# A change to a kernel

A Trainium2 kernel in raw Bass. Each change is traced through the code before it is run; then its result is given, and at the end why.

## The inputs

From the reference program:

~~~python
kernel_name = 'mk_macaron_d2_jaxref_r8_bc55f7'
~~~

The reference program's inputs, by name, type and shape:

~~~text
L0_attn_x: float32 [8, 512, 128]
L0_attn_Wq: float32 [1024, 128]
L0_attn_Wk: float32 [1024, 128]
L0_attn_Wv: float32 [1024, 128]
L0_attn_Wo: float32 [128, 1024]
L0_attn_bo: float32 [128]
L0_ffn_w_gate: float32 [352, 128]
L0_ffn_w_up: float32 [352, 128]
L0_ffn_w_down: float32 [128, 352]
L1_attn_w_qkv: float32 [6, 128, 384]
L1_attn_w_out: float32 [6, 128, 128]
L1_attn_b_out: float32 [6, 128]
L1_attn_gamma: float32 [6, 128]
L1_attn_beta: float32 [6, 128]
L1_ffn_Wg: float32 [8, 128]
L1_ffn_W1: float32 [8, 256, 128]
L1_ffn_W2: float32 [8, 256, 128]
L1_ffn_W3: float32 [8, 128, 256]
~~~

## The kernel

This version passes the check below. Parts that the changes do not touch are left out, as marked.

~~~python
from contextlib import ExitStack
import concourse.bass as bass
from concourse import mybir
F32 = mybir.dt.float32
I32 = mybir.dt.int32
F16 = mybir.dt.float16
BF16 = mybir.dt.bfloat16
ALU = mybir.AluOpType
ACT = mybir.ActivationFunctionType
AX = mybir.AxisListType
ds = bass.ds
P = 128
NB = 8
TPB = 4
SEQ = TPB * P
NT = NB * TPB
HEADS, DH = 16, 64
# ... lines 18 to 21 left out
BLK = 16
E = 8
EH = 256
DEPTH = 6
REGION = NT * P + P
NTILES = 2 * NT + 8
DUMP = NTILES * P
ROW = 144
LN_EPS = 1e-5
SM_EPS = 1e-10
W_ATTN = 64.0
# ... lines 33 to 39 left out
    def __init__(self, eng, sem, base=0):
        self.eng, self.sem, self.base, self.n = eng, sem, base, 0
    def link(self, ins):
        self.n += 1
        ins.then_inc(self.sem, 1)
        self.eng.wait_ge(self.sem, self.base + self.n)
LN_LINKS = 15
FP4_LINKS = 8
def ln_stats(nc, ch, src, w, summed=False):
# ... lines 49 to 54 left out
    var, y, s, mean, gap = (w[x][:, 0:n] for x in ("var", "rstd", "tmp", "mean", "gap"))
    v.tensor_tensor(mean, even[:, :, 1], odd[:, :, 1], ALU.add)
    v.tensor_tensor(gap, even[:, :, 1], odd[:, :, 1], ALU.subtract)
    ch.link(v.scalar_tensor_tensor(out=s, in0=even[:, :, 2], scalar=P * LN_EPS, in1=odd[:, :, 2], op0=ALU.add, op1=ALU.add))
    v.tensor_scalar(mean, mean, 0.5, None, ALU.mult)
    ch.link(v.scalar_tensor_tensor(out=gap, in0=gap, scalar=0.25, in1=gap, op0=ALU.mult, op1=ALU.mult))
    ch.link(v.scalar_tensor_tensor(out=var, in0=s, scalar=1.0 / P, in1=gap, op0=ALU.mult, op1=ALU.add))
# ... lines 62 to 64 left out
        ch.link(v.scalar_tensor_tensor(out=s, in0=s, scalar=-0.5, in1=var, op0=ALU.mult, op1=ALU.mult))
        ch.link(v.scalar_tensor_tensor(out=y, in0=s, scalar=1.5, in1=y, op0=ALU.add, op1=ALU.mult))
def ln_rstd_on_pool(nc, ch, w):
    p = nc.gpsimd
    even, odd = w["stats"][:, :, 0:3], w["stats"][:, :, 3:6]
    var, y, s, mean, gap = (w[x][:] for x in ("var", "rstd", "tmp", "mean", "gap"))
# ... lines 71 to 83 left out
        last = p.tensor_tensor(y, y, s, ALU.mult)
        ch.link(last)
def ln_apply(nc, src, dst, w, first=0):
    for t in range(src.shape[1]):
        c = slice(first + t, first + t + 1)
        last = nc.vector.tensor_scalar(dst[:, t, :], src[:, t, :], w["mean"][:, c], w["rstd"][:, c], ALU.subtract, ALU.mult)
    return last
def layer_norm(nc, ch, src, dst, w, summed=False):
    ln_stats(nc, ch, src, w, summed)
    ch.link(ln_apply(nc, src, dst, w))
def fp4_grid(nc, ch, src, q, scale, w):
# ... lines 95 to 99 left out
    wide = lambda a: a.unsqueeze(2).to_broadcast([P, nb, BLK])
    ch.link(nc.vector.tensor_reduce(amax, blk(src), AX.X, ALU.max, apply_absolute_value=True))
# ... lines 102 to 120 left out
    ch.link(nc.vector.scalar_tensor_tensor(out=ratio, in0=square, scalar=FLOOR, in1=ratio, op0=ALU.add, op1=ALU.add))
# ... lines 122 to 126 left out
def ln_scratch(sb, tag, n=TPB):
    return {"stats": sb(f"{tag}_stats", [P, n, 6]), **{x: sb(f"{tag}_{x}", [P, n]) for x in ("mean", "gap", "var", "rstd", "tmp")}}
GATE_BATCHES = 2
GATE_TILES = GATE_BATCHES * TPB
GATE_CHUNKS = NT // GATE_TILES
def gate_store(s, split_weights):
    wide = [P, GATE_TILES, E]
    store = {n: s.sb(f"gate_{n}", wide) for n in ("rest", "key", "is1", "is2", "at1", "at2", "place")}
    store.update({n: s.sb(f"gate_{n}", [P, GATE_TILES]) for n in ("v1", "v2", "k1", "ex", "p1", "shift")})
    store["chosen"] = [s.sb(f"gate_chosen{i}", wide, F16) for i in range(2)]
    store["xTb"] = [split_weights[:, i, :] for i in range(2)]
    store["logits"] = s.sb("gate_logits", [P, NT, E])
    store["before"], store["here"] = s.sb("gate_before", [P, GATE_CHUNKS + 1, E], F16), s.sb("gate_here", [P, E])
# ... lines 140 to 145 stand in the diff
    return slice(c * GATE_TILES, (c + 1) * GATE_TILES)
def gate_constants(nc, pool, gate, rows, first, last):
    p = nc.gpsimd
    p.memset(gate["earlier"][:], 1.0)
    p.memset(gate["ones"][:], 1.0)
    p.memset(gate["before"][:, 0, :], 0.0)
    for k in range(2):
        p.memset(rows[k][:, :, P:ROW], 0.0)
# ... lines 154 to 157 left out
                    pattern=[[1, P]], channel_multiplier=-1)
# ... lines 159 to 167 stand in the diff
    ch.link(nc.gpsimd.tensor_tensor(gate["shift"][:], w["mean"][:], w["rstd"][:], ALU.mult))
# ... lines 169 to 177 stand in the diff
    return last
def gate_logits(nc, mem, out, b):
    for t in range(TPB):
        last = nc.tensor.matmul(out[:, t * E:(t + 1) * E], mem["gate"]["xTb"][b % 2][:, t * P:(t + 1) * P], mem["wgT"][:], start=True,
                                stop=True)
    return last
def gate_pick(nc, ch, mem, src, value, onehot):
    v, gate = nc.vector, mem["gate"]
    wide = [P, GATE_TILES, E]
    bc = lambda a: a.unsqueeze(2).to_broadcast(wide)
# ... lines 188 to 192 left out
def gate_first_choice(nc, ch, mem, lg):
    gate_pick(nc, ch, mem, lg, mem["gate"]["v1"], mem["gate"]["is1"])
def gate_second_choice(nc, ch, mem, lg):
    v, gate = nc.vector, mem["gate"]
    ch.link(v.scalar_tensor_tensor(out=gate["rest"][:], in0=gate["is1"][:], scalar=-3e38, in1=lg, op0=ALU.mult, op1=ALU.add))
    gate_pick(nc, ch, mem, gate["rest"][:], gate["v2"], gate["is2"])
    return v.tensor_tensor(gate["v2"][:], gate["v2"][:], gate["v1"][:], ALU.subtract)
def gate_chosen(nc, gate, c):
    return nc.vector.tensor_tensor(gate["chosen"][c % 2][:], gate["is1"][:], gate["is2"][:], ALU.add)
def gate_count(nc, ch, gate, c):
    ch.link(nc.vector.tensor_reduce(gate["here"][:], gate["chosen"][c % 2][:].rearrange("p t e -> p e t"), AX.X, ALU.add))
    return nc.vector.tensor_tensor(gate["before"][:, c + 1, :], gate["before"][:, c, :], gate["here"][:], ALU.add)
def gate_weights(nc, ch, gate, rows, c):
    v, own = nc.vector, gate_rows(c)
    ch.link(v.tensor_scalar(gate["p1"][:], gate["ex"][:], 1.0, None, ALU.add))
    ch.link(v.reciprocal(rows[0][:, own, P + 1:P + 2].rearrange("p t o -> p (t o)"), gate["p1"][:]))
    v.tensor_tensor(rows[1][:, own, P + 1], gate["ex"][:], rows[0][:, own, P + 1], ALU.mult)
def gate_places(nc, gate, out, c):
    sel, n = gate["chosen"][c % 2], GATE_TILES * E
    nc.tensor.matmul(out[:, 0:n], gate["earlier"][:], sel[:].rearrange("p t e -> p (t e)"), start=True, stop=False, skip_group_check=True)
    nc.tensor.matmul(out[:, 0:n].rearrange("p (t e) -> p t e", e=E), gate["ones"][:],
                     gate["before"][:, c, :].unsqueeze(1).to_broadcast([P, GATE_TILES, E]), start=False, stop=False, skip_group_check=True)
    for t in range(GATE_TILES - 1):
        later = GATE_TILES - 1 - t
        last = nc.tensor.matmul(out[:, (t + 1) * E:n].rearrange("p (t e) -> p t e", e=E), gate["ones"][:],
                                sel[:, t, :].unsqueeze(1).to_broadcast([P, later, E]), start=False, stop=(t == GATE_TILES - 2),
                                skip_group_check=True)
    return last
def gate_slots(nc, ch, gate, ranks, c):
    v = nc.vector
    wide = [P, GATE_TILES, E]
    ch.link(v.tensor_tensor(gate["place"][:], ranks.rearrange("p (t e) -> p t e", e=E),
                            gate["step"][:, 0:E].unsqueeze(1).to_broadcast(wide), ALU.add))
    v.tensor_tensor(gate["at1"][:], gate["is1"][:], gate["place"][:], ALU.mult)
    ch.link(v.tensor_tensor(gate["at2"][:], gate["is2"][:], gate["place"][:], ALU.mult))
    v.tensor_reduce(gate["slot_f"][:, 0, :], gate["at1"][:], AX.X, ALU.add)
    ch.link(v.tensor_reduce(gate["slot_f"][:, 1, :], gate["at2"][:], AX.X, ALU.add))
    return v.tensor_copy(gate["slot"][:, :, gate_rows(c)], gate["slot_f"][:])
class Scope:
    def __init__(self, nc, ctx, tag):
        self.nc, self.ctx, self.tag, self.sems = nc, ctx, tag, []
    def sb(self, name, shape, dt=F32):
        return self.ctx.enter_context(self.nc.sbuf_tensor(f"{self.tag}_{name}", shape, dt))
    def bank(self, name, n=1):
        shape = [P, 512] if n == 1 else [P, n, 512]
        return self.ctx.enter_context(self.nc.psum_tensor(f"{self.tag}_{name}", shape, F32))
    def sem(self, name):
        self.sems.append(self.ctx.enter_context(self.nc.semaphore(f"{self.tag}_{name}")))
        return self.sems[-1]
def clear_spent(sp, mem):
    for sem in mem["spent"]:
        sp.sem_clear(sem)
def load_stage(nc, mem, dram):
    with ExitStack() as ctx:
# ... lines 247 to 255 left out
        zeroed, loaded, chain, q_done, dq_done, turned = (
            s.sem(n) for n in ("zeroed", "loaded", "chain", "q_done", "dq_done", "turned"))
        REST = INTER - 2 * P
        with nc.Block() as block:
# ... lines 260 to 282 left out
            def _(pool):
                ident = mem["ident"]
                nc.gpsimd.memset(ident[:], 0.0).then_inc(dq_done, 1)
# ... lines 286 to 294 left out
            def _(dve):
# ... lines 296 to 302 left out
                nc.vector.sem_inc(q_done, 1)
                fp4_grid(nc, ch, wd[:], q_d[:], sc_d[:], w)
                nc.vector.sem_inc(q_done, 1)
# ... lines 306 to 313 left out
                        last = nc.tensor.transpose(banks[i][:, j * P:(j + 1) * P], src[:, j * P:(j + 1) * P], mem["ident"][:])
                    last.then_inc(turned, 1)
        mem["spent"] = s.sems
def ffn_stage(nc, mem, tag, splits=(), w_loaded=None, dram=None, ahead=None, gate=None):
    UT = 2
    SIZES = (2, 4, 4, 4, 2)
    FIRST = (0, 2, 6, 10, 14)
    GROUPS = len(SIZES)
# ... lines 322 to 326 left out
    halves_before = [sum(halves[:g]) for g in range(GROUPS)]
# ... lines 328 to 336 left out
    with ExitStack() as ctx:
# ... lines 338 to 340 left out
        shift = s.sb("shift", [P, NT])
        called = s.sb("called", [P, 1])
# ... lines 343 to 355 left out
        hq = [s.sb(f"hq{i}", [P, UT, INTER_PAD]) for i in range(2)]
        hqT = [s.sb(f"hqT{i}", [P, UT, INTER_PAD]) for i in range(2)]
        gated, up, turn_h = (s.bank(n, UT) for n in ("gate", "up", "turn_h"))
        turn_x, down = s.bank("turn_x"), s.bank("down")
        (chain, known, centred, xn_done, xr_done, xs_done, xg_done, xq_done, x_turned, xqT_ready) = (s.sem(n) for n in (
            "chain", "known", "centred", "xn_done", "xr_done", "xs_done", "xg_done", "xq_done", "x_turned", "xqT_ready"))
        (gu_done, silu_done, h_done, hr_done, hs_done, hg_done, hq_done, h_turned, hqT_ready, down_done, added, padded, w_scaled,
         w_hi) = (s.sem(n) for n in ("gu_done", "silu_done", "h_done", "hr_done", "hs_done", "hg_done", "hq_done", "h_turned",
                                     "hqT_ready", "down_done", "added", "padded", "w_scaled", "w_hi"))
# ... lines 365 to 375 stand in the diff
                clear_spent(sp, mem)
                if dram is None:
                    return
                sp.dma_start(mem["w12T"][:, :, 0:EH], dram["w1T"]).then_inc(mem["moe_w_loaded"], 16)
                sp.dma_start(mem["w12T"][:, :, EH:2 * EH], dram["w2T"]).then_inc(mem["moe_w_loaded"], 16)
                sp.dma_start(mem["w3T"][:], dram["w3T"].rearrange("e (j p) d -> p e j d", p=P)).then_inc(mem["moe_w_loaded"], 16)
                sp.dma_start(mem["wgT"][:], dram["wgT"]).then_inc(mem["moe_w_loaded"], 16)
# ... lines 383 to 387 left out
                sp.dma_start(mem["boutb"][:], dram["b_out"].to_broadcast([P, DEPTH, P])).then_inc(mem["l1_w_loaded"], 16)
            @block.vector
            def _(dve):
# ... lines 391 to 419 left out
                def stats(first, last):
                    dve.wait_ge(added, last)
                    for t in range(first * UT, last * UT):
                        done = v.bn_stats(mem["x_stats"][:, t, :], mem["x"][:, t, :])
                    return done
                ln_stats(nc, ch, mem["x"][:], lnw, True)
                v.tensor_scalar(shift[:], lnw["mean"][:], -1.0, None, ALU.mult).then_inc(known, 1)
# ... lines 427 to 436 left out
                counted = 0
                for n in range(UNITS):
# ... lines 439 to 441 left out
                    v.sem_inc(h_done, 1)
# ... lines 443 to 450 left out
                    elif n in ratio_at:
# ... lines 452 to 463 stand in the diff
                    add(n)
# ... lines 465 to 483 stand in the diff
                nc.gpsimd.memset(hq[1][:, :, INTER:INTER_PAD], 0.0).then_inc(padded, 1)
                def x_rescale(g, j):
                    pool.wait_ge(xg_done, g + 1 - READY)
                    if g > READY:
                        pool.wait_ge(x_turned, halves_before[g])
# ... lines 489 to 494 left out
                gate_chain = Chain(pool, gate_links)
                if gate:
                    gate_constants(nc, pool, gate, rows, gate_first, gate_set)
                for n in range(UNITS):
# ... lines 499 to 507 left out
                    nc.gpsimd.tensor_tensor(
                        hq[i][:, :, 0:INTER].rearrange("p t (b k) -> p t b k", k=BLK),
# ... lines 510 to 519 stand in the diff
                        pool.wait_ge(w_hi, k + 1)
                        nc.gpsimd.tensor_tensor(lo, src, hi, ALU.subtract)
            @block.scalar
            def _(act):
                def silu_gate(n):
                    act.wait_ge(gu_done, n + 1)
                    nc.scalar.activation(silu[:], gated[:, :, 0:INTER], ACT.Silu).then_inc(silu_done, 1)
                def h_squares(n):
                    act.wait_ge(hr_done, n + 1)
                    nc.scalar.activation(h_square[:], h_ratio[:], ACT.Square, scale=CURVE).then_inc(hs_done, 1)
                def x_squares(g):
                    act.wait_ge(xr_done, g + 1 - READY)
                    n = SIZES[g] * UT * P
                    nc.scalar.activation(x_square[:, 0:n], x_ratio[:, 0:n], ACT.Square, scale=CURVE).then_inc(xs_done, 1)
                def h_out(n):
                    act.wait_ge(h_turned, n + 1)
                    nc.scalar.copy(hqT[n % 2][:], turn_h[:, :, 0:INTER_PAD]).then_inc(hqT_ready, 1)
                def x_out(g, j):
                    act.wait_ge(x_turned, halves_before[g] + j + 1)
                    nc.scalar.copy(xqT[g % 2][:, j * HALF:(j + 1) * HALF], turn_x[:]).then_inc(xqT_ready, 1)
                def norm(g, first, last):
# ... lines 541 to 543 left out
                    for k in range(first, min(last, 2 * n)):
                        c = start + k % n
                        if k < n:
                            done = nc.scalar.activation(xn[:, k, :], mem["x"][:, c, :], ACT.Identity, bias=shift[:, c:c + 1])
                            if k == n - 1:
                                done.then_inc(centred, 1)
                                act.wait_ge(centred, g - 1)
                        else:
                            done = nc.scalar.activation(xn[:, k - n, :], xn[:, k - n, :], ACT.Identity, scale=lnw["rstd"][:, c:c + 1])
                            if k == 2 * n - 1:
                                done.then_inc(xn_done, 1)
# ... lines 555 to 566 left out
                for n in range(UNITS):
# ... lines 568 to 585 left out
                    if 0 <= k < len(splits):
                        src, hi, lo, scale = splits[k]
                        if phase == 0:
                            if k == 0:
                                act.wait_ge(*w_loaded)
                            nc.scalar.mul(src, src, scale).then_inc(w_scaled, 1)
# ... lines 592 to 610 stand in the diff
            def _(pe):
                def gate_up(n):
                    g = group_of[n]
                    u = n - FIRST[g]
                    if u % 2 == 0:
                        pe.wait_ge(xqT_ready, halves_before[g] + u // 2 + 1)
                    for t in range(UT):
                        lhs = xqT[g % 2][:, (u * UT + t) * P:(u * UT + t + 1) * P]
# ... lines 619 to 621 left out
                def turn(g, j):
                    if g < READY:
                        pe.wait_ge(mem["ahead_done"], 3)
                    else:
# ... lines 626 to 631 stand in the diff
                    last.then_inc(x_turned, 1)
                def turn_units(n):
# ... lines 634 to 637 left out
                    for t in range(UT):
                        for j in range(3):
                            last = nc.tensor.transpose(turn_h[:, t, j * P:(j + 1) * P], hq[i][:, t, j * P:(j + 1) * P],
                                                       mem["ident"][:])
                    last.then_inc(h_turned, 1)
                def way_down(n):
# ... lines 644 to 646 left out
                    for t in range(UT):
                        for j in range(3):
# ... lines 649 to 654 stand in the diff
                for n in range(UNITS):
                    if n + 1 < UNITS:
                        pe.wait_ge(h_done, n + 1)
                        gate_up(n + 1)
                    if n:
# ... lines 660 to 686 stand in the diff
        s = Scope(nc, ctx, tag)
        lnw = ln_scratch(s.sb, "ln", NT)
        if summed:
            lnw["stats"] = mem["x_stats"]
# ... lines 691 to 693 left out
        shift = s.sb("shift", [P, NT])
        chain, known, xn_dve, xn_act, t_done, x_hi, x_lo = (s.sem(n) for n in (
            "chain", "known", "xn_dve", "xn_act", "t_done", "x_hi", "x_lo"))
        cols = lambda b: slice(b * SEQ, (b + 1) * SEQ)
        with nc.Block() as block:
# ... lines 699 to 724 left out
            def _(act):
                def high(b):
                    act.wait_ge(t_done, b + 1)
                    nc.scalar.copy(mem["xT"][:, 0, cols(b)], turned[b % RING][:]).then_inc(x_hi, 1)
                act.wait_ge(known, 1)
                for b in range(NB):
                    if b >= RING:
                        act.wait_ge(t_done, b - RING + 1)
                    for t in (1, 3):
                        c = b * TPB + t
                        last = nc.scalar.activation(xn[b % RING][:, t, :], mem["x"][:, c, :], ACT.Identity, bias=shift[:, c:c + 1],
                                                    scale=lnw["rstd"][:, c:c + 1])
# ... lines 737 to 748 left out
                        last = nc.tensor.transpose(turned[b % RING][:, t * P:(t + 1) * P], xn[b % RING][:, t, :], mem["ident"][:])
                    last.then_inc(t_done, 1)
        mem["spent"] = s.sems
def attn_stage(nc, mem, tag, splits=(), ahead=None):
    with ExitStack() as ctx:
# ... lines 754 to 758 left out
        QUAD = P // 4
# ... lines 760 to 771 left out
        ones = mem["spare"][:, 0:QUAD]
# ... lines 773 to 784 left out
        pv, sums, proj, out = (s.bank(n) for n in ("pv", "sums", "proj", "out"))
# ... lines 786 to 797 left out
        with nc.Block() as block:
# ... lines 799 to 812 left out
            def _(pool):
# ... lines 814 to 818 left out
                for g in range(PAIRS_ALL):
# ... lines 820 to 822 left out
                    for kt in range(1, TPB):
                        for head in range(2):
                            acc = psum[g % 2][:, head, :]
                            before = pT[g % 2][:, head, 0, :] if kt == 1 else acc
# ... lines 827 to 829 left out
                            done = nc.gpsimd.tensor_tensor(acc, before, pT[g % 2][:, head, kt, :], ALU.add)
# ... lines 831 to 836 left out
                    if phase == 0 and 0 <= k < len(splits):
                        src, hi, lo, scale = splits[k]
# ... lines 839 to 935 left out
                nc.vector.tensor_tensor(own[:], mem["ident"][:, 0:TPB], mem["ident"][:, DH:DH + TPB], ALU.add)\
# ... lines 937 to 962 left out
            def _(act):
# ... lines 964 to 995 left out
                def early(g):
# ... lines 997 to 1007 left out
                    if b is not None:
                        act.wait_ge(early_centred, b + 1)
                        for t in range(TPB):
                            c = b * TPB + t
                            done = nc.scalar.activation(early_xn[:, t, :], early_xn[:, t, :], ACT.Identity, scale=early_ln["rstd"][:, c:c + 1])
# ... lines 1013 to 1046 left out
            def _(pe):
                XY = [(0, 0), (0, 1), (1, 0)]
                def scores(g, qt):
# ... lines 1050 to 1053 left out
                    for head in range(2):
                        rows = halves[head]
# ... lines 1056 to 1063 left out
                    nc.tensor.transpose(max_bank, nmax[:], mem["ident"][:]).then_inc(m_done, 1)
                def scores_turned(g, kt):
# ... lines 1066 to 1069 left out
                    for n, (k_of, q_of) in enumerate(((high_of, high_of), (high_of, low_of), (low_of, high_of))):
                        for head in range(2):
                            if n == 0 and (g or kt):
                                pe.wait_ge(exp_done, 8 * g + 2 * kt + head - 1)
                            rows = halves[head]
                            nc.tensor.matmul(turned[head][:], k_of[1][k][rows, tile], q_of[0][k][rows, :], start=(n == 0), stop=False)
                def less_maximum(g, kt):
                    if kt == 0:
                        pe.wait_ge(m_out, g + 1)
                    for head in range(2):
                        rows = halves[head]
# ... lines 1081 to 1142 left out
                for g in PERIODS:
                    for kt in range(TPB):
# ... lines 1145 to 1166 left out
                        elif kt == 3:
                            if live(g - 1):
                                values(g - 1, 3)
                            if live(g):
                                project(g, 2)
# ... lines 1172 to 1181 stand in the diff
    DESTS = 5
    GROUPS = NTILES // TPB
    PAIRS_ALL = NTILES // 2
    with ExitStack() as ctx:
        s = Scope(nc, ctx, tag)
        lnw = ln_scratch(s.sb, "ln", NT)
        if summed:
# ... lines 1189 to 1195 stand in the diff
        reach, first = s.sb("reach", [1, NTILES, E]), s.sb("first", [1, NTILES, E])
        of, since, cap = s.sb("of", [1, NTILES]), s.sb("since", [1, NTILES]), s.sb("cap", [1, 1])
        tile_expert, tile_row = s.sb("tile_expert", [1, NTILES], I32), s.sb("tile_row", [1, NTILES], I32)
        xin = [s.sb(f"xin{i}", [P, TPB, ROW]) for i in range(RING)]
        x16 = [s.sb(f"x16_{i}", [P, 2, SEQ], F16) for i in range(2)]
# ... lines 1201 to 1211 left out
        (chain, consts, xn_done, t_done, x_out, l_done, l_out, copied, gap_done, ex_done, sel_done, rank_done, slot_done,
         summed_up, counted, count_out, padded, scattered) = (s.sem(n) for n in (
             "chain", "consts", "xn_done", "t_done", "x_out", "l_done", "l_out", "copied", "gap_done", "ex_done",
             "sel_done", "rank_done", "slot_done", "summed_up", "counted", "count_out", "padded", "scattered"))
        x_turned, x_hi, x_lo, hid_done, silu_done, g_done, g_turned, g_hi, g_lo, y_done, y_half, y_out, dest_done, added, both = (
            s.sem(n) for n in ("x_turned", "x_hi", "x_lo", "hid_done", "silu_done", "g_done", "g_turned", "g_hi", "g_lo",
                               "y_done", "y_half", "y_out", "dest_done", "added", "both"))
        x_in = [s.sem(f"x_in{i}") for i in range(RING)]
        scat = [s.sem(f"scat{i}") for i in range(YS)]
        y_loaded = [s.sem(f"y_loaded{b}") for b in range(NB)]
        dram_rows, dram_y = mem["dram_rows"], mem["dram_y"]
# ... lines 1223 to 1225 left out
        with nc.Block() as block:
            @block.sync
            def _(sp):
                clear_spent(sp, mem)
                sp.wait_ge(count_out, 1)
                for e in range(E):
                    n = sp.value_load(count_i[0:1, e:e + 1], min_val=0, max_val=NT * P)
                    sp.dma_start(dram_rows[ds(n + e * REGION, P), :], pad[:]).then_inc(padded, 16)
                n = sp.value_load(count_i[0:1, E - 1:E], min_val=0, max_val=NT * P)
                sp.dma_start(dram_rows[ds(n + ((E - 1) * REGION + P), P), :], pad[:]).then_inc(padded, 16)
                def rows_of(n):
                    _, found = nc.values_load_multi_w_load_instructions(tile_row[0:1, n * TPB:(n + 1) * TPB], engines=[mybir.EngineType.SP],
                                                                        min_val=0, max_val=E * REGION, skip_runtime_bounds_check_because="the table is made on the chip within these bounds")
# ... lines 1239 to 1245 stand in the diff
                        sp.wait_ge(x_turned, n - RING + 1)
                        sp.wait_ge(dest_done, n - RING + 1)
                    found = ahead.pop(0)
                    for t in range(TPB):
                        sp.dma_start(xin[n % RING][:, t, :], dram_rows[ds(found[t], P), :]).then_inc(x_in[n % RING], 16)
                    if n + 2 < GROUPS:
                        ahead.append(rows_of(n + 2))
# ... lines 1253 to 1255 left out
                for b in range(NB):
                    for k in range(2):
                        sp.dma_start(rows[k][:, tiles(b), 0:P], by_token[:, b, k, :, :]).then_inc(y_loaded[b], 16)
# ... lines 1259 to 1263 left out
            @block.gpsimd
            def _(pool):
# ... lines 1266 to 1274 stand in the diff
                nc.gpsimd.memset(pad[:], 0.0)
                nc.gpsimd.iota(dump[:], pattern=[[P, NTILES]], base=0, channel_multiplier=1).then_inc(consts, 1)
                for c in range(DONE, CHUNKS):
                    pool.wait_ge(slot_done, c - DONE + 1)
                    pool.wait_ge(copied, CB * (c - DONE + 1))
                    send(c)
# ... lines 1281 to 1287 left out
            def _(dve):
                ch = Chain(dve, chain)
                v = nc.vector
                def gate_of(c):
# ... lines 1292 to 1294 left out
                    gate_second_choice(nc, ch, mem, logits[:, gate_rows(c), :]).then_inc(gap_done, 1)
                    if n >= 2:
                        dve.wait_ge(rank_done, n - 1)
                    gate_chosen(nc, gate, c).then_inc(sel_done, 1)
                    dve.wait_ge(sel_done, n + 1)
                    gate_count(nc, ch, gate, c).then_inc(summed_up, 1)
# ... lines 1301 to 1303 left out
                    gate_slots(nc, ch, gate, rank_bank[c % 2][:, 0:GATE_TILES * E], c).then_inc(slot_done, 1)
# ... lines 1305 to 1340 left out
                dve.wait_ge(counted, 1)
# ... lines 1342 to 1465 left out
                        last = nc.tensor.transpose(xb[:, t * P:(t + 1) * P], xin[n % RING][:, t, 0:P], mem["ident"][:])
# ... lines 1467 to 1531 left out
                        last = nc.tensor.matmul(whole, mem["ident"][:], rows[k][:, tiles(b), 0:P], start=(k == 0), stop=(k == 1))
                    last.then_inc(both, 1)
        mem["spent"] = s.sems
def linear_attn_stage(nc, mem, tag):
    with ExitStack() as ctx:
# ... lines 1537 to 1560 left out
        gate, rows = mem["gate"], mem["rows"]
# ... lines 1562 to 1565 left out
        with nc.Block() as block:
# ... lines 1567 to 1639 left out
            def _(pool):
# ... lines 1641 to 1663 left out
                for b in range(GATE_BATCHES):
                    normed = rows[0][:, batch(b), 0:P]
                    wide = lambda n: gate["ln"][n][:, batch(b)].unsqueeze(2).to_broadcast([P, TPB, P])
                    links.link(nc.gpsimd.tensor_tensor(normed, mem["x"][:, batch(b), :], wide("mean"), ALU.subtract))
                    nc.gpsimd.tensor_tensor(normed, normed, wide("rstd"), ALU.mult).then_inc(gate_xn, 1)
            @block.scalar
            def _(act):
                act.wait_ge(mem["l1_w_loaded"], 16 * 6)
                for s in SLOTS:
# ... lines 1673 to 1675 left out
                    if live(s + 1):
                        l = (s + 1) // NB
                        act.wait_ge(th_done, s + 2)
                        nc.scalar.activation(hT[(s + 1) % 6][:], th[:], ACT.Identity, bias=mem["betaT"][:, l:l + 1],
                                             scale=mem["gammaT"][:, l:l + 1]).then_inc(hT_done, 1)
# ... lines 1681 to 1709 left out
            def _(pe):
                mm = nc.tensor.matmul
                pe.wait_ge(mem["l1_w_loaded"], 16 * 6)
                for s in SLOTS:
# ... lines 1714 to 1724 left out
                            last = nc.tensor.transpose(th[:, tiles[t]], xn[(s + 1) % 4][:, t, :], mem["ident"][:])
# ... lines 1726 to 1744 left out
                            last = nc.tensor.transpose(etb[:, tiles[t]], eq[(s - 1) % 2][:, tiles[t]], mem["ident"][:])
# ... lines 1746 to 1752 left out
                    if STEPS + 1 <= s < STEPS + 3:
                        b = s - STEPS - 1
                        pe.wait_ge(gate_xn, b + 1)
                        pe.wait_ge(hT_done, STEPS)
                        pe.wait_ge(eq_done, STEPS)
                        gate_turn(nc, mem, (th, qb[0])[b], b).then_inc(gate_t, 1)
# ... lines 1759 to 1765 left out
                pe.wait_ge(gate_x, GATE_BATCHES)
                gate_logits(nc, mem, qb[1], 0)
                gate_logits(nc, mem, qb[1][:, TPB * E:], 1).then_inc(gate_l, 1)
                pe.wait_ge(ek_done, STEPS)
                pe.wait_ge(gate_sel, 1)
                gate_places(nc, gate, kb, 0).then_inc(gate_rank, 1)
# ... lines 1772 to 1785 left out
def macaron_kernel(nc, dram, out, stages):
    with ExitStack() as ctx:
        s = Scope(nc, ctx, "m")
        row_store = [s.sb("rows0", [P, NT, ROW]), s.sb("rows1", [P, 6 * HEADS * DH])]
        first_use = row_store[0][:].rearrange("p t c -> p (t c)")
        mem = {
            "x": s.sb("x", [P, NT, P]), "ident": s.sb("ident", [P, P]),
            "rank": s.sb("rank", [P, E]), "x_stats": s.sb("x_stats", [P, NT, 6]),
            "wguT": s.sb("wguT", [P, 2 * INTER]), "wdT": s.sb("wdT", [P, INTER_PAD]),
            "woT": s.sb("woT", [P, PAIRS, P]), "wo16": s.sb("wo16", [P, 2, PAIRS, P], F16), "bo": s.sb("bo", [P, P]),
            "w12T": s.sb("w12T", [P, E, 2 * EH]), "w12_16": s.sb("w12_16", [P, 2, E, 2 * EH], F16),
# ... lines 1797 to 1803 stand in the diff
            "w_attn": row_store[1][:, 0:3 * HEADS * DH].rearrange("p (i n) -> p i n", i=3),
            "w_attn16": row_store[1][:, 3 * HEADS * DH:].bitcast(F16).rearrange("p (i a n) -> p i a n", i=3, a=2),
            "spare": first_use[:, NT * P:],
            "rows": [row_store[0][:], row_store[1][:, 0:NT * ROW].rearrange("p (t c) -> p t c", c=ROW)],
            "dram_rows": nc.dram_tensor("by_expert", [E * REGION + P, ROW], F32, kind="Internal").ap(),
            "dram_y_all": nc.dram_tensor("by_token", [DUMP + 2 * NT * P, P], F32, kind="Internal").ap(),
        }
        mem["dram_y"] = mem["dram_y_all"][DUMP:DUMP + 2 * NT * P, :]
# ... lines 1812 to 1819 left out
        def second_ffn():
            mem["gate"] = gate_store(s, mem["w12T"])
            ffn_stage(nc, mem, "f1", ahead=mem["ahead"], gate=mem["gate"])
        run = {
# ... lines 1824 to 1830 stand in the diff
        }
        for name in stages:
            run[name]()
STAGES = ("load", "ffn0", "norm0", "attn", "ffn1", "moe0", "lin", "moe1", "finish")
# ... lines 1835 to 1859 left out
~~~

## The check

Each version is built for the chip and then run in the instruction-level simulator with its race detector on. The run must end, and the outputs must be finite and agree with the reference within bounds. A version can fail by a data race, a semaphore race, a deadlock, NaN or inf, wrong values, a read of memory that it has not written, or a refusal by the build. The simulator fills memory that was never written with NaN and refuses most reads of bytes that still belong to an earlier tile. The race detector takes semaphore waits and drains, with what follows from them, as order. Queue order serves between TensorE's matmuls and transposes, except in the row-tile case below; on another engine it does not order a compute instruction's write after an earlier compute instruction's read, whatever the distance. It also counts as data races, when nothing orders them, two engines on one PSUM bank and 32-partition quadrant, reads included; two matmuls from different row tiles of one tiling mode into one bank and quadrant; and two Pool instructions in which different Q7 cores both read or both write the same 16 partitions, the cores being counted from each operand's start partition. A wait on an engine's compute instruction covers its earlier compute instructions. Most reads of SBUF or PSUM bytes last written under another tensor's name are refused, padding included.

## Change 1, to the kernel above

~~~diff
--- before.py
+++ after.py
@@ -140,6 +140,8 @@
     store["slot"], store["slot_f"] = s.sb("gate_slot", [P, 2, NT], I32), s.sb("gate_slot_f", [P, 2, GATE_TILES])
     store["earlier"], store["ones"] = s.sb("gate_earlier", [P, P], F16), s.sb("gate_ones", [P, P], F16)
     store["step_i"], store["step"] = s.sb("gate_step_i", [P, E + NTILES], I32), s.sb("gate_step", [P, E + NTILES])
+    store["at"] = s.sb("gate_at", [P, 2, GATE_TILES, E])
+    store["four"], store["two"] = s.sb("gate_four", [P, 2, GATE_TILES, 4]), s.sb("gate_two", [P, 2, GATE_TILES, 2])
     store["ln"] = ln_scratch(s.sb, "gate_ln", GATE_TILES)
     return store
 def gate_rows(c):
@@ -159,9 +161,9 @@
     for k in range(2):
         p.iota(rows[k].bitcast(I32)[:, :, P:P + 1], pattern=[[P, NT], [1, 1]], base=DUMP + k * NT * P, channel_multiplier=1)
     p.tensor_copy(gate["step"][:], gate["step_i"][:]).then_inc(last, 1)
-def gate_rstd(nc, ch, gate, x_stats):
+def gate_rstd(nc, ch, gate, x_stats, c=0):
     w = dict(gate["ln"])
-    w["stats"] = x_stats[:, gate_rows(0), :]
+    w["stats"] = x_stats[:, gate_rows(c), :]
     ln_rstd_on_pool(nc, ch, w)
 def gate_shift(nc, ch, gate):
     w = gate["ln"]
@@ -169,9 +171,30 @@
     return nc.gpsimd.tensor_scalar(gate["shift"][:], gate["shift"][:], -1.0, 0.0, ALU.mult, ALU.add)
 def gate_norm(nc, gate, x, rows, b):
     for t in range(b * TPB, (b + 1) * TPB):
-        last = nc.scalar.activation(rows[0][:, t, 0:P], x[:, t, :], ACT.Identity, bias=gate["shift"][:, t:t + 1],
-                                    scale=gate["ln"]["rstd"][:, t:t + 1])
+        c = t % GATE_TILES
+        last = nc.scalar.activation(rows[0][:, t, 0:P], x[:, t, :], ACT.Identity, bias=gate["shift"][:, c:c + 1],
+                                    scale=gate["ln"]["rstd"][:, c:c + 1])
     return last
+def fold_on_pool(nc, ch, src, wide, narrow, out, op):
+    p = nc.gpsimd
+    ch.link(p.tensor_tensor(wide, src[..., 0:4], src[..., 4:8], op))
+    ch.link(p.tensor_tensor(narrow, wide[..., 0:2], wide[..., 2:4], op))
+    return p.tensor_tensor(out, narrow[..., 0:1], narrow[..., 1:2], op)
+def pool_count(nc, ch, gate, c):
+    by_expert = gate["chosen"][c % 2][:].rearrange("p t e -> p e t")
+    ch.link(fold_on_pool(nc, ch, by_expert, gate["four"][:, 0], gate["two"][:, 0], gate["here"][:].unsqueeze(2), ALU.add))
+    return nc.gpsimd.tensor_tensor(gate["before"][:, c + 1, :], gate["before"][:, c, :], gate["here"][:], ALU.add)
+def pool_slots(nc, ch, gate, c):
+    p = nc.gpsimd
+    wide = [P, GATE_TILES, E]
+    ch.link(p.tensor_tensor(gate["place"][:], gate["place"][:], gate["step"][:, 0:E].unsqueeze(1).to_broadcast(wide), ALU.add))
+    p.tensor_tensor(gate["at"][:, 0], gate["is1"][:], gate["place"][:], ALU.mult)
+    ch.link(p.tensor_tensor(gate["at"][:, 1], gate["is2"][:], gate["place"][:], ALU.mult))
+    ch.link(fold_on_pool(nc, ch, gate["at"], gate["four"][:], gate["two"][:], gate["slot_f"][:].unsqueeze(3), ALU.add))
+    return p.tensor_copy(gate["slot"][:, :, gate_rows(c)], gate["slot_f"][:])
+def send_row(nc, mem, t, k):
+    return nc.gpsimd.indirect_dma_start(mem["dram_rows"], bass.IndirectOffsetOnAxis(mem["gate"]["slot"][:, k, t:t + 1], 0),
+                                        mem["rows"][k][:, t, :], None)
 def gate_turn(nc, mem, out, b):
     for t in range(TPB):
         last = nc.tensor.transpose(out[:, t * P:(t + 1) * P], mem["rows"][0][:, b * TPB + t, 0:P], mem["ident"][:])
@@ -365,11 +388,16 @@
         (gate_first, gate_set, gate_links, gate_stats, gate_known, gate_xn, gate_t, gate_x, gate_l, gate_gap, gate_ex,
          gate_sel, gate_sum, gate_rank) = (s.sem(f"gate_{n}") for n in (
              "first", "set", "links", "stats", "known", "xn", "t", "x", "l", "gap", "ex", "sel", "sum", "rank"))
+        own_out, own_gap, own_ex, own_sel, own_sum, own_rank, own_ranked, own_weights, own_slots = (s.sem(f"own_{n}") for n in (
+            "out", "gap", "ex", "sel", "sum", "rank", "ranked", "weights", "slots"))
         rows = mem["rows"]
         turned_logits = turn_x[:, 0:GATE_TILES * E].rearrange("p (t e) -> p t e", e=E)
-        STATS_AT = 8
-        NORM_AT = 10
-        TURN_AT = FIRST[GROUPS - 1] - 1
+        STATS_AT = (8, 12)
+        NORM_AT = {9: 0, 10: 1, 13: 2, 14: 3}
+        TURN_AT = {10: 0, 11: 1, 14: 2, 15: 3}
+        CHOOSE_AT, SLOTS_AT = 12, 13
+        SEND_AT = {SLOTS_AT + 1: range(0, 4), SLOTS_AT + 2: range(4, 2 * GATE_TILES)}
+        ranks_bank = down[:, UT * P:UT * P + GATE_TILES * E]
         with nc.Block() as block:
             @block.sync
             def _(sp):
@@ -452,12 +480,24 @@
                         x_ratios(ratio_at[n])
                     elif n in rounded_at:
                         x_round(rounded_at[n])
-                    elif gate and n == STATS_AT:
-                        stats(counted, GATE_TILES // UT).then_inc(gate_stats, 1)
-                        counted = GATE_TILES // UT
+                    elif gate and n in STATS_AT:
+                        upto = (STATS_AT.index(n) + 1) * (GATE_TILES // UT)
+                        stats(counted, upto).then_inc(gate_stats, 1)
+                        counted = upto
                     elif n >= 4:
                         stats(counted, min(counted + 2, n - 3))
                         counted = min(counted + 2, n - 3)
+                    if gate and n == CHOOSE_AT:
+                        lg = gate["logits"][:, gate_rows(0), :]
+                        dve.wait_ge(own_out, 1)
+                        gate_first_choice(nc, ch, mem, lg)
+                        gate_second_choice(nc, ch, mem, lg).then_inc(own_gap, 1)
+                        gate_chosen(nc, gate, 0).then_inc(own_sel, 1)
+                    elif gate and n == SLOTS_AT + 1:
+                        dve.wait_ge(own_ex, 1)
+                        dve.wait_ge(gate_set, 1)
+                        gate_weights(nc, ch, gate, rows, 0)
+                        v.sem_inc(own_weights, 1)
                     dve.wait_ge(hs_done, n + 1)
                     fp4_round(nc, ch, h_ratio[:], h_square[:], hg[i][:]).then_inc(hg_done, 1)
                 for n in range(UNITS - 3, UNITS):
@@ -465,19 +505,20 @@
                     stats(counted, n + 1)
                     counted = n + 1
                     if gate and n == UNITS - 3:
-                        dve.wait_ge(gate_l, 1)
+                        dve.wait_ge(gate_l, 2)
+                        dve.wait_ge(own_slots, 1)
                         gate_first_choice(nc, ch, mem, turned_logits)
                     elif gate and n == UNITS - 2:
                         gate_second_choice(nc, ch, mem, turned_logits).then_inc(gate_gap, 1)
-                        gate_chosen(nc, gate, 0).then_inc(gate_sel, 1)
-                        dve.wait_ge(gate_sel, 1)
-                        gate_count(nc, ch, gate, 0).then_inc(gate_sum, 1)
+                        gate_chosen(nc, gate, 1).then_inc(gate_sel, 1)
                 if gate:
+                    dve.wait_ge(gate_sel, 1)
+                    dve.wait_ge(own_sum, 1)
+                    gate_count(nc, ch, gate, 1).then_inc(gate_sum, 1)
                     dve.wait_ge(gate_ex, 1)
-                    dve.wait_ge(gate_set, 1)
-                    gate_weights(nc, ch, gate, rows, 0)
+                    gate_weights(nc, ch, gate, rows, 1)
                     dve.wait_ge(gate_rank, 1)
-                    gate_slots(nc, ch, gate, turn_x[:, SEQ // 2:SEQ // 2 + GATE_TILES * E], 0)
+                    gate_slots(nc, ch, gate, turn_x[:, SEQ // 2:SEQ // 2 + GATE_TILES * E], 1)
             @block.gpsimd
             def _(pool):
                 nc.gpsimd.memset(hq[0][:, :, INTER:INTER_PAD], 0.0).then_inc(padded, 1)
@@ -510,10 +551,26 @@
                         hg[i][:].rearrange("p (t b k) -> p t b k", t=UT, k=BLK),
                         hsc[i][:].rearrange("p (t b) -> p t b", t=UT).unsqueeze(3)
                         .to_broadcast([P, UT, INTER // BLK, BLK]), ALU.mult).then_inc(hq_done, 1)
-                    if gate and n == STATS_AT:
+                    if gate and n == STATS_AT[0]:
                         pool.wait_ge(gate_stats, 1)
                         gate_rstd(nc, gate_chain, gate, mem["x_stats"])
                         gate_shift(nc, gate_chain, gate).then_inc(gate_known, 1)
+                    elif gate and n == STATS_AT[1]:
+                        pool.wait_ge(gate_stats, 2)
+                        pool.wait_ge(gate_xn, GATE_BATCHES)
+                        gate_rstd(nc, gate_chain, gate, mem["x_stats"], 1)
+                        gate_shift(nc, gate_chain, gate).then_inc(gate_known, 1)
+                    elif gate and n == SLOTS_AT:
+                        pool.wait_ge(own_sel, 1)
+                        pool_count(nc, gate_chain, gate, 0).then_inc(own_sum, 1)
+                        pool.wait_ge(own_ranked, 1)
+                        pool_slots(nc, gate_chain, gate, 0).then_inc(own_slots, 1)
+                    if gate and n in SEND_AT:
+                        pool.wait_ge(own_slots, 1)
+                        pool.wait_ge(own_weights, 1)
+                        pool.wait_ge(own_out, 2)
+                        for m in SEND_AT[n]:
+                            send_row(nc, mem, m // 2, m % 2).then_inc(mem["rows_sent"], 16)
                     k, phase = divmod(n - SPLITS_FROM, 2)
                     if phase == 1 and 0 <= k < len(splits):
                         src, hi, lo, scale = splits[k]
@@ -592,19 +649,30 @@
                         else:
                             act.wait_ge(w_scaled, k + 1)
                             nc.scalar.copy(hi, src).then_inc(w_hi, 1)
-                    if gate and NORM_AT <= n < NORM_AT + GATE_BATCHES:
-                        act.wait_ge(gate_known, 1)
+                    if gate and n in NORM_AT:
+                        act.wait_ge(gate_known, 1 + NORM_AT[n] // GATE_BATCHES)
                         act.wait_ge(gate_set, 1)
-                        gate_norm(nc, gate, mem["x"], rows, n - NORM_AT).then_inc(gate_xn, 1)
-                    if gate and n == NORM_AT + GATE_BATCHES:
+                        gate_norm(nc, gate, mem["x"], rows, NORM_AT[n]).then_inc(gate_xn, 1)
+                    if gate and n in TURN_AT:
+                        b = TURN_AT[n]
+                        act.wait_ge(gate_t, b + 1)
+                        nc.scalar.copy(gate["xTb"][b % 2][:], turn_x[:]).then_inc(gate_x, 1)
+                    if gate and n == CHOOSE_AT - 1:
+                        act.wait_ge(gate_l, 1)
+                        nc.scalar.copy(gate["logits"][:, gate_rows(0), :], turned_logits).then_inc(own_out, 1)
+                    elif gate and n == CHOOSE_AT:
                         act.wait_ge(gate_xn, GATE_BATCHES)
-                        nc.scalar.copy(rows[1][:, gate_rows(0), 0:P], rows[0][:, gate_rows(0), 0:P])
-                    if gate and TURN_AT <= n < TURN_AT + GATE_BATCHES:
-                        b = n - TURN_AT
-                        act.wait_ge(gate_t, b + 1)
-                        nc.scalar.copy(gate["xTb"][b][:], turn_x[:]).then_inc(gate_x, 1)
+                        nc.scalar.copy(rows[1][:, gate_rows(0), 0:P], rows[0][:, gate_rows(0), 0:P]).then_inc(own_out, 1)
+                        act.wait_ge(own_rank, 1)
+                        nc.scalar.copy(gate["place"][:], ranks_bank.rearrange("p (t e) -> p t e", e=E)).then_inc(own_ranked, 1)
+                    elif gate and n == SLOTS_AT:
+                        act.wait_ge(own_gap, 1)
+                        nc.scalar.activation(gate["ex"][:], gate["v2"][:], ACT.Exp).then_inc(own_ex, 1)
+                        nc.scalar.activation(called[:], mem["ident"][:, 0:1], ACT.Silu)
                 h_out(UNITS - 1)
                 if gate:
+                    act.wait_ge(gate_xn, 2 * GATE_BATCHES)
+                    nc.scalar.copy(rows[1][:, gate_rows(1), 0:P], rows[0][:, gate_rows(1), 0:P])
                     act.wait_ge(gate_gap, 1)
                     nc.scalar.activation(gate["ex"][:], gate["v2"][:], ACT.Exp).then_inc(gate_ex, 1)
             @block.tensor
@@ -626,6 +694,8 @@
                         pe.wait_ge(xq_done, made(g) + j + 1)
                     if halves_before[g] + j:
                         pe.wait_ge(xqT_ready, halves_before[g] + j)
+                    if gate and g == GROUPS - 1:
+                        pe.wait_ge(own_out, 1)
                     for t in range(GT // 2):
                         c = j * HALF + t * P
                         last = nc.tensor.transpose(turn_x[:, t * P:(t + 1) * P], xq_of(g)[:, c:c + P], mem["ident"][:])
@@ -649,6 +719,17 @@
                             last = nc.tensor.matmul(down[:, t * P:(t + 1) * P], hqT[n % 2][:, t, j * P:(j + 1) * P],
                                                     mem["wdT"][:, j * P:(j + 1) * P], start=(j == 0), stop=(j == 2))
                     last.then_inc(down_done, 1)
+                def gate_turned(b):
+                    pe.wait_ge(gate_xn, b + 1)
+                    pe.wait_ge(xqT_ready, halves_before[GROUPS - 1] + b // GATE_BATCHES)
+                    if b:
+                        pe.wait_ge(gate_x, b)
+                    gate_turn(nc, mem, turn_x, b).then_inc(gate_t, 1)
+                def gate_product(c):
+                    pe.wait_ge(mem["moe_w_loaded"], 64)
+                    pe.wait_ge(gate_x, GATE_BATCHES * (c + 1))
+                    gate_logits(nc, mem, turn_x, 0)
+                    gate_logits(nc, mem, turn_x[:, TPB * E:], 1).then_inc(gate_l, 1)
                 pe.wait_ge(padded, 2)
                 turn(0, 0)
                 gate_up(0)
@@ -660,27 +741,25 @@
                         turn_units(n - 1)
                     for g, j in turns_at.get(n, ()):
                         turn(g, j)
-                    if gate and TURN_AT <= n < TURN_AT + GATE_BATCHES:
-                        b = n - TURN_AT
-                        pe.wait_ge(gate_xn, b + 1)
-                        pe.wait_ge(xqT_ready, halves_before[GROUPS - 1] + 1)
-                        if b:
-                            pe.wait_ge(gate_x, b)
-                        gate_turn(nc, mem, turn_x, b).then_inc(gate_t, 1)
+                    if gate and n in TURN_AT:
+                        gate_turned(TURN_AT[n])
                     if n >= 2:
                         way_down(n - 2)
+                    if gate and n == CHOOSE_AT - 1:
+                        gate_product(0)
+                    elif gate and n == CHOOSE_AT:
+                        pe.wait_ge(gate_set, 1)
+                        pe.wait_ge(own_sel, 1)
+                        gate_places(nc, gate, down[:, UT * P:], 0).then_inc(own_rank, 1)
                 if gate:
-                    pe.wait_ge(mem["moe_w_loaded"], 64)
-                    pe.wait_ge(gate_x, GATE_BATCHES)
-                    gate_logits(nc, mem, turn_x, 0)
-                    gate_logits(nc, mem, turn_x[:, TPB * E:], 1).then_inc(gate_l, 1)
+                    gate_product(1)
                 way_down(UNITS - 2)
                 turn_units(UNITS - 1)
                 way_down(UNITS - 1)
                 if gate:
-                    pe.wait_ge(gate_set, 1)
                     pe.wait_ge(gate_sel, 1)
-                    gate_places(nc, gate, turn_x[:, SEQ // 2:], 0).then_inc(gate_rank, 1)
+                    pe.wait_ge(own_sum, 1)
+                    gate_places(nc, gate, turn_x[:, SEQ // 2:], 1).then_inc(gate_rank, 1)
         mem["spent"] = s.sems
 def norm_stage(nc, mem, tag, summed=False):
     with ExitStack() as ctx:
@@ -1172,10 +1251,10 @@
                             if live(g + 1):
                                 max_turned(g + 1)
         mem["spent"] = s.sems
-def expert_stage(nc, mem, tag, out=None, summed=False, sums=False):
+def expert_stage(nc, mem, tag, out=None, summed=False, sums=False, done=1, sent=0):
     CB = GATE_BATCHES
     CHUNKS = GATE_CHUNKS
-    DONE = 1
+    DONE = done
     FIRST_B = DONE * CB
     RING = 3
     YS = 4
@@ -1189,7 +1268,7 @@
             lnw["stats"] = mem["x_stats"]
         rows = mem["rows"]
         gate = mem["gate"]
-        xTb, logits, slot, ones, before, step = (gate[n] for n in ("xTb", "logits", "slot", "ones", "before", "step"))
+        xTb, logits, ones, before, step = (gate[n] for n in ("xTb", "logits", "ones", "before", "step"))
         pad = s.sb("pad", [P, ROW])
         count_i = s.sb("count_i", [1, E], I32)
         need, start = s.sb("need", [1, 2 * E]), [s.sb(f"start{i}", [1, 2 * E]) for i in range(2)]
@@ -1239,7 +1318,9 @@
                     return found
                 ahead = [rows_of(0), rows_of(1)]
                 sp.wait_ge(padded, 16 * (E + 1))
-                sp.wait_ge(scattered, 16 * 2 * NT)
+                sp.wait_ge(scattered, 16 * 2 * (NT - sent * GATE_TILES))
+                if sent:
+                    sp.wait_ge(mem["rows_sent"], 16 * 2 * sent * GATE_TILES)
                 for n in range(GROUPS):
                     if n >= RING:
                         sp.wait_ge(g_done, TPB * (n - RING + 1))
@@ -1266,9 +1347,9 @@
                 def send(c):
                     for t in range(c * GATE_TILES, (c + 1) * GATE_TILES):
                         for k in range(2):
-                            nc.gpsimd.indirect_dma_start(dram_rows, bass.IndirectOffsetOnAxis(slot[:, k, t:t + 1], 0), rows[k][:, t, :],
-                                                         None).then_inc(scattered, 16)
-                send(0)
+                            send_row(nc, mem, t, k).then_inc(scattered, 16)
+                for c in range(sent, DONE):
+                    send(c)
                 nc.gpsimd.memset(need[:, E:2 * E], 0.0)
                 nc.gpsimd.memset(start[0][:, 0:E], 0.0)
                 nc.gpsimd.memset(start[1][:, 0:E], 0.0)
@@ -1797,7 +1878,7 @@
             "w3_16": s.sb("w3_16", [P, E, EH // P, 2, P], F16), "w3T": s.sb("w3T", [P, E, EH // P, P]), "wgT": s.sb("wgT", [P, E]),
             "wqkv": s.sb("wqkv", [P, DEPTH, 3 * P]), "wv1T": s.sb("wv1T", [P, DEPTH, P]), "wout": s.sb("wout", [P, DEPTH, P]),
             "gammaT": s.sb("gammaT", [P, DEPTH]), "betaT": s.sb("betaT", [P, DEPTH]), "boutb": s.sb("boutb", [P, DEPTH, P]),
-            "ahead": s.sb("ahead", [P, 3 * SEQ]), "ahead_done": s.sem("ahead_done"),
+            "ahead": s.sb("ahead", [P, 3 * SEQ]), "ahead_done": s.sem("ahead_done"), "rows_sent": s.sem("rows_sent"),
             "x_loaded": s.sem("x_loaded"), "attn_w_loaded": s.sem("attn_w_loaded"), "moe_w_loaded": s.sem("moe_w_loaded"),
             "l1_w_loaded": s.sem("l1_w_loaded"), "stored": s.sem("stored"),
             "xT": first_use[:, 0:NT * P].bitcast(F16).rearrange("p (a n) -> p a n", a=2),
@@ -1824,7 +1905,7 @@
             "load": lambda: load_stage(nc, mem, dram),
             "ffn0": lambda: ffn_stage(nc, mem, "f0", attn_splits, (mem["attn_w_loaded"], 16 * 5), dram), "norm0": lambda: norm_stage(nc, mem, "n0", True),
             "attn": lambda: attn_stage(nc, mem, "at", moe_splits, mem["ahead"]), "ffn1": second_ffn,
-            "moe0": lambda: expert_stage(nc, mem, "m0", summed=True, sums=True),
+            "moe0": lambda: expert_stage(nc, mem, "m0", summed=True, sums=True, done=2, sent=1),
             "lin": lambda: linear_attn_stage(nc, mem, "la"),
             "moe1": lambda: expert_stage(nc, mem, "m1", out_tiles, summed=True), "finish": lambda: finish_stage(nc, mem),
             "store": lambda: store_stage(nc, mem, out_tiles),
~~~

### Trace

1. Hunks in order.
- `gate_store`: new SBUF `at` [P,2,8,8], `four`, `two`.
- `gate_rstd` takes chunk `c`; `gate_norm` indexes `shift` and `rstd` by `t % GATE_TILES`.
- New Pool helpers `fold_on_pool`, `pool_count`, `pool_slots`, `send_row`.
- `ffn_stage`: nine `own_*` semaphores; new schedules; `ranks_bank = down[:, 256:320]`.
- DVE: stats at n=8 and 12; chunk-0 choice at n=12, weights at n=14; tail handles chunk 1.
- Pool: second rstd at 12, count and slots at 13, sends at 14 and 15 on `rows_sent`.
- ACT: norms at 9, 10, 13, 14; `xTb` copies at 10, 11, 14, 15; logits copy at 11; `rows[1]` and rank copies at 12; Exp and a Silu into `called` at 13.
- PE: `turn` of the last group waits `own_out`; `gate_turned`, `gate_product`; `gate_places` into `down` at 12.
- `expert_stage`: `done`, `sent`; scatter waits split; `rows_sent` in `mem`; `moe0` gets `done=2, sent=1`.

2. Constants. `SIZES` sums to 16 units and `FIRST[4]` = 14, so n runs 0..15. The old `TURN_AT` was 13. `down` is one bank of 512 columns; `way_down` writes columns 0:256 (UT=2), so `ranks_bank` has its own columns but the same bank and all four quadrants.

3. Pool legality. `fold_on_pool` in `pool_count` uses `ALU.add` on an F16 view `[P,e,t]` with 8 tiles, folded 8→4→2→1 into F32 `here`; all operands are in SBUF and start at partition 0, so each Q7 core stays on its own 16 partitions. `pool_slots` reads `place` in SBUF, filled by ACT from PSUM. It passes `gate["at"]` as a bare handle and indexes it with `src[..., 0:4]`; whether the builder accepts an ellipsis there is not shown. Reads after writes are linked: the link on `at[:,1]` covers `at[:,0]`, and each fold stage is linked. `four[:,0]` is read in the count's second fold and rewritten in `pool_slots` after three further links.

4. Can the rank write into `down` collide with DVE's `add`? PE at n=12 issues `way_down(10)`, then `gate_places` into `down[:, 256:]` after `pe.wait_ge(own_sel, 1)`. The tail `for n in range(UNITS - 3, UNITS): add(n)` means the loop adds units 0..12, so iteration n runs `add(n-3)`; the call site is left out. DVE increments `own_sel` in iteration 12, after `add(9)` or before it, depending on that site. The condition `stats(counted, min(counted + 2, n - 3))` waits `added >= n-3`, and the n=8 stats need `added >= 4`. At n=12 the stats need `added >= 8`. Either placement satisfies these.

5. The access that matters is `add(10)`, in DVE iteration 13. It reads `down[:, 0:256]` once `down_done >= 11`, which `way_down(10)` raises at PE n=12, before `gate_places`. So `down_done` does not order `gate_places` before `add(10)`. Another path is needed. DVE iteration 13 also produces `h_done` from the gate/up result of unit 13. PE issues `gate_up(n + 1)` at the top of iteration n, so `gate_up(13)` is issued at the top of n=12, ahead of `gate_places`; it gives no order either.

6. A path through ACT. In iteration 12 ACT does `act.wait_ge(own_rank, 1)` and copies `ranks_bank`. That block sits at the end of ACT's iteration, after the left-out lines 568 to 585. DVE iteration 13 needs `silu_done` for unit 13 before `h_done`. PE waits `h_done >= n+1` before `gate_up(n+1)`, so at PE n=12, DVE has made h for unit 12 and `gate_up(13)` follows. If ACT issues `silu_gate(13)` in its iteration 13, then it follows the rank copy in ACT's queue, and a wait on `silu_done` covers the earlier copy, which itself followed `own_rank`. If ACT issues `silu_gate(n+1)` within iteration n, `silu_gate(13)` precedes the copy; then `h_squares(13)` in ACT iteration 13 follows it, but DVE waits `hs_done` only at the end of its iteration 13. The order of `add` against these waits is left out, so the printed lines neither close nor prove this conflict. The Trainium skill's page "PSUM — Partial Sum Buffer" states that disjoint columns in one bank and quadrant still collide.

7. The later write, `way_down(11)` at PE n=13, against ACT's rank copy. It needs `hqT` of unit 11 and the `down` columns freed by `add(10)`; its waits are left out. `h_out(11)` follows `turn_units(11)` at PE n=12. The printed tail `h_out(UNITS - 1)` puts `h_out(n-1)` in ACT iteration n, so `h_out(11)` precedes the copy and does not cover it. PE n=13 waits `h_done >= 14`, which rests on `silu_gate(13)`, the same question as step 6. With the final `h_out` as the only ACT tail and DVE indexed by n for `hs_done`, `silu_gate(n)` in iteration n is the plain reading, and it closes both.

8. `turn_x`. `gate_turned(0)` at n=10 waits `xqT_ready >= halves_before[4]`, so group 3's copies are done. b=1 waits `gate_x >= 1`; `gate_product(0)` waits `gate_x >= 2`. The last group's `turn` waits `own_out >= 1`, the logits copy. b=2 waits `xqT_ready >= halves_before[4]+1` and b=3 waits `gate_x >= 3`. `gate_product(1)` waits `gate_x >= 4`. `xTb[0]` is overwritten at ACT n=14 after `gate_t >= 3`, which covers the earlier product on PE.

9. `gate["ln"]` and `shift` reuse. Pool at n=12 waits `gate_xn >= 2` before rewriting; ACT norms 2 and 3 wait `gate_known >= 2`. `x` for units 4..7 is final through `gate_stats` 2, which follows `added >= 8`.

10. Choice buffers. The tail waits `own_slots` before rewriting `is1`. `v2` is read by ACT's Exp at 13; DVE waited `own_ex` at 14. `ex` is rewritten after `gate_gap`, which covers the chunk-0 weights on DVE. `own_weights` comes from `v.sem_inc` after an unlinked `tensor_tensor` into `rows[1][:, own, P+1]`, which the sends read. The same PSUM page warns that a sequencer increment need not mean completion; whether `sem_inc` is an engine instruction here is not shown. `fp4_grid` followed by `nc.vector.sem_inc(q_done, 1)` hides its last line, so this stays open.

11. Deadlock. ACT 12 waits `own_rank`; PE 12 needs `own_sel`; DVE 12 raises it before `dve.wait_ge(hs_done, 13)`, needing `own_out` from ACT 11. ACT 13's norm needs Pool 12, which needs DVE's stats at 12. Pool 14 needs `own_weights` from DVE 14, raised before `hg_done` of 14. No cycle appears.

12. Counts. Sends: 4 + 12 = 16 DMAs, 256 = `16*2*1*8`. `scattered`: chunks 1..3, 48 DMAs, 768 = `16*2*24`. Pad DMAs start at each expert's count, beyond the sent rows.

13. Weighing. No fault is certain on the printed lines. Two remain possible: the shared `down` bank at n=12, and the `own_weights` increment after an unlinked write. The riskiest access is the rank write and copy in `down`, closed by `act.wait_ge(own_rank, 1)` ahead of the next Silu if ACT is ordered as step 7 reads. The forecast is a narrow pass, with a data race the next most likely result.

Verdict before the run: it passes the check (chance of passing: 52 in 100).

### Result

The version failed with a data race.

~~~text
PsumBankConflict: PSUM bank conflict (core 0): DVE READ(f1_down) and the earlier PE WRITE(f1_down) both use PSUM bank 7, partitions 0-31, and nothing orders them: the earlier instruction is PE instruction #5892 and engine DVE is only synchronized with PE instructions through #5883.
Prior Instruction I-16431 :  PE Matmult out=[dt.float32@f1_down_set+312:[[512, 128], [1, 8]]] in=[dt.float16@m_gate_chosen0_set+48:[[64, 128], [1, 8]], dt.float16@m_gate_ones_set:[[128, 128], [1, 128]]] start_tensor_calc=False stop_tensor_calc=True tile_size=(128, 128) tile_position=(0, 0)  update:S[f1_own_rank]++1
Current Instruction I-15513 : DVE TensorScalarPtr wait:S[f1_down_done]>=11 out=[dt.float32@m_x_set+2560:[[4096, 128], [1, 256]]] in=[dt.float32@f1_down_set:[[512, 128], [1, 256]], 0.5, dt.float32@m_x_set+2560:[[4096, 128], [1, 256]]] op0=AluOpType.mult reverse0=False op1=AluOpType.add reverse1=False apply_transpose=False is_tensor_scalar_addr=False is_scalar_tensor_tensor=True is_tensor_tensor_scan=False negate_second_output=False  update:S[f1_added]++1
~~~

## Trying a fix

Step 5 found it: the DVE read is `add(10)`, whose only wait is `down_done` >= 11, met at PE #5883, the end of `way_down(10)`. The nine matmuls of `gate_places`, #5884 to #5892, follow it into PSUM bank 7. The read must also follow ACT's `own_ranked` copy; `own_weights`, open in step 10, moves onto the write itself.

~~~diff
--- before.py
+++ after.py
@@ -230,5 +230,5 @@
     ch.link(v.tensor_scalar(gate["p1"][:], gate["ex"][:], 1.0, None, ALU.add))
     ch.link(v.reciprocal(rows[0][:, own, P + 1:P + 2].rearrange("p t o -> p (t o)"), gate["p1"][:]))
-    v.tensor_tensor(rows[1][:, own, P + 1], gate["ex"][:], rows[0][:, own, P + 1], ALU.mult)
+    return v.tensor_tensor(rows[1][:, own, P + 1], gate["ex"][:], rows[0][:, own, P + 1], ALU.mult)
 def gate_places(nc, gate, out, c):
     sel, n = gate["chosen"][c % 2], GATE_TILES * E
@@ -497,8 +497,9 @@
                         dve.wait_ge(own_ex, 1)
                         dve.wait_ge(gate_set, 1)
-                        gate_weights(nc, ch, gate, rows, 0)
-                        v.sem_inc(own_weights, 1)
+                        gate_weights(nc, ch, gate, rows, 0).then_inc(own_weights, 1)
                     dve.wait_ge(hs_done, n + 1)
                     fp4_round(nc, ch, h_ratio[:], h_square[:], hg[i][:]).then_inc(hg_done, 1)
+                    if gate and n == CHOOSE_AT:
+                        dve.wait_ge(own_ranked, 1)
                 for n in range(UNITS - 3, UNITS):
                     add(n)
~~~

DVE ends iteration 12 only after ACT has copied the ranks, and that copy waited for `own_rank`; so `add(10)`, likely in iteration 13, follows both users of the bank. `way_down(11)` is then covered too if, as is likely, it waits for `added`. The wait stands after `own_sel` and `hg_done`, so a cycle would need ACT or PE work of iteration 12 that rests on DVE iteration 13. That, or another fault hidden behind the first, is the remaining risk; a pass is likelier. Chance of passing: 77 in 100.

The patched version passed the check.

The run confirms that ordering DVE after ACT's rank copy removes the conflict; it was not run on a chip. That is a cure: the ranks stay in `down`. It orders more than the pair needs, since everything in DVE iteration 13 waits for the copy. The call of `add` in the main loop is not printed; that `add(10)` comes after the new wait is inferred from the units that the tail adds and from the pass. "whose only wait is `down_done` >= 11" says too much: that is the wait printed on the instruction. The `own_weights` hunk was not tested alone, so its need is unproven.

## Why change 1 failed

Two engines may not use one PSUM bank and quadrant unordered, even on disjoint columns; the check and the Trainium skill's page "PSUM — Partial Sum Buffer" agree on it. Before the change the ranks went to `turn_x`, and the printed PE writes into `down` were those of `way_down`, whose completion `down_done` carries.

On a chip (not run) an overlap raises `PSUM_COLLISION`, status 1004, and the reader mostly gets wrong data.

The trace in hindsight. Step 5 named the reported pair, and step 6 rightly left it open.

Step 7 went wrong: "`silu_gate(n)` in iteration n is the plain reading, and it closes both." It assumed two unprinted placements, that of `silu_gate` and that of `add` after the `silu_done` wait. Step 6 had itself called the second one left out. The message shows that at least one is false; which one is not printed.

Step 13 repeated the error: `act.wait_ge(own_rank, 1)` orders ACT, and DVE only through a later ACT increment that DVE waits for, directly or through another engine. In the failing version's printed code only ACT waits on `own_rank` and only Pool on `own_ranked`. A new writer in a bank that DVE reads for every unit, with no printed wait that orders it before `add(10)`, should have turned the forecast to a data race.

Step 10's doubt about `own_weights` was neither confirmed nor refuted: the failing run did not report it, and the patched version moved the increment together with the other repair.

The counts in steps 2 and 12 recount correctly.

To carry over. When a change places a new matmul output in spare columns of a PSUM bank that another engine reads or writes, check each such access in the same quadrants. It must either be finished before the new matmul starts, or follow the new matmul's completion through a wait, direct or through another engine. The engine that reads the new output out of the bank must be ordered in the same way against those of the accesses that a different engine makes. A semaphore raised by an earlier matmul on the same queue does not cover the new one.
